# A change to a kernel

A Trainium2 kernel in Tile. Each change is traced through the code before it is run; then its result is given, and at the end why.

## The inputs

From the reference program:

~~~python
kernel_name = 'mk_conv_preact_d2_conv_nchw256_27b024'
~~~

The reference program's inputs, by name, type and shape:

~~~text
x: float32 [8, 256, 64, 64]
L0_conv_w1: float32 [32, 256]
L0_conv_b1: float32 [32]
L0_conv_w2: float32 [32, 256]
L0_conv_b2: float32 [32]
L0_conv_w3: float32 [256, 256]
L0_conv_b3: float32 [256]
L0_conv_bn1_g: float32 [320]
L0_conv_bn1_b: float32 [320]
L0_conv_bn1_m: float32 [320]
L0_conv_bn1_v: float32 [320]
L0_conv_cw1: float32 [32, 320]
L0_conv_bn2_g: float32 [32]
L0_conv_bn2_b: float32 [32]
L0_conv_bn2_m: float32 [32]
L0_conv_bn2_v: float32 [32]
L0_conv_cw2: float32 [288, 32]
L0_conv_cb2: float32 [288]
L1_conv_Wq: float32 [256, 256]
L1_conv_bq: float32 [256]
L1_conv_Wk: float32 [256, 256]
L1_conv_bk: float32 [256]
L1_conv_Wv: float32 [256, 256]
L1_conv_bv: float32 [256]
L1_conv_Wp: float32 [64, 2]
L1_conv_bp: float32 [64]
L1_conv_Wfc: float32 [2304, 256]
L1_conv_w1: float32 [256, 1, 3, 3]
L1_conv_w2: float32 [256, 1, 3, 3]
L1_conv_rate1: float32 []
L1_conv_rate2: float32 []
~~~

## The kernel

This version passes the check below. Parts that the changes do not touch are left out, as marked.

~~~python
from contextlib import ExitStack
import numpy as np
import concourse.bass as bass
import concourse.tile as tile
from concourse import mybir
from concourse.masks import make_identity
from concourse._compat import with_exitstack
F32 = mybir.dt.float32
BF16 = mybir.dt.bfloat16
AF = mybir.ActivationFunctionType
ALU = mybir.AluOpType
AX = mybir.AxisListType
PSUM = bass.MemoryType.PSUM
DRAM = bass.MemoryType.DRAM
P = 128
C = 256
NCT = C // P
H = W = 64
HW = H * W
R = 8
BAND = R * W
NB = H // R
GN_EPS = 1e-5
BN_EPS = 1e-5
REL = 32
KK = 9
NQR = P // REL
SR = R // NQR
SHARE = C // REL
PIECE = SR * W
RUN = (SR - 1) * (W + 2) + W
TG = 2, 3
HP = W + 2
HR = R + 2
HEADS = 4
HD = C // HEADS
KA = 7
PAD = KA // 2
WP = W + 2 * PAD
TQ = 8
NT = W // TQ
NQ = TQ * TQ
RP = R + 2 * PAD
KW = TQ + 2 * PAD
NKEY = KW * KW
CHUNK = R * KW
NPROB = 2 * CHUNK
NEG = -1.0e30
AHEAD = NB + 4
AHEAD0 = AHEAD + NB + 1
STEPS = NCT * NT // 2
TAPS_AT = (1, 2, 3, 4, 5), (0, 2, 4)
PRODUCTS_AT = ((1, 2),) * 5, ((7, 14, 10), (9, 17, 13), (12, 20, 16))
CB3, CBQ, CBK, CBP, CWP0, CWP1, CW1, CW2, CBV = 0, 1, 2, 3, 4, 5, 6, 15, 24
NCHAN = 25
PG, PB, PM, PV, PB21, PG2, PB2, PM2, PV2, PCB2 = 0, 3, 6, 9, 12, 13, 14, 15, 16, 17
NPAR = 26
RLOC, RR1, RR2 = 0, WP, WP + 1
NROW = WP + 2
def taps(first, last, i, j):
    r0, r1 = max(first, 1 - i), min(last, H + 1 - i)
    return r0, r1, max(0, 1 - j), min(W, W + 1 - j)
@with_exitstack
def conv_layers_kernel(ctx: ExitStack, tc: tile.TileContext, ins: dict, out: bass.AP):
    nc = tc.nc
    x_in = ins["x"]
    B = x_in.shape[0]
    const = ctx.enter_context(tc.tile_pool(name="const", bufs=1))
    def x_tile(use, b, i):
        bufs = {"xs": 1, "xc": 2, "xr": 2}[use]
        return w0.tile([P, NCT, BAND], F32, tag=use, name=f"{use}_{b}_{i}", bufs=bufs)
    def load_x(b, i, use, t=None):
        t = x_tile(use, b, i) if t is None else t
        nc.sync.dma_start(
            out=t, in_=x_in[b].rearrange("(t p) n -> p t n", p=P)[:, :, i * BAND : (i + 1) * BAND]
        )
        return t
    late = []
    def load(name, shape, src=None, now=True):
        t = const.tile(shape, F32, name=f"c_{name}")
        late.append(lambda: nc.scalar.dma_start(out=t, in_=ins[name] if src is None else src))
        if now:
            late.pop()()
        return t
    gmat = load("gmat", [P, P])
    par = load("par", [P, NPAR])
# ... lines 87 to 95 left out
    wk = load("wk", [P, NCT, C], ins["wk"].rearrange("(t p) n -> p t n", p=P), now=False)
    wv = load("wv", [P, NCT, C], ins["wv"].rearrange("(t p) n -> p t n", p=P), now=False)
    wfc_in = ins["wfc"].rearrange("(t p) k n -> p t k n", p=P)
    wfc = load("wfc", [P, NCT, KK - 1, C], wfc_in[:, :, : KK - 1], now=False)
    ident = const.tile([P, P], F32, name="ident")
    make_identity(nc, ident)
    mask = load("mask", [P, NKEY], now=False)
    probs = [const.tile([P, 2, NPROB], F32, name=f"prob_{i}") for i in range(3)]
    x3n = [const.tile([P, R, HP], F32, name=f"x3n_{ct}") for ct in range(NCT)]
    h2n = [const.tile([P, SR, HP], F32, name=f"h2n_{i}") for i in range(2)]
    for t in probs + x3n + h2n:
        nc.gpsimd.memset(t, 0.0)
    def rstd_(out_, var, eps):
        nc.vector.tensor_scalar(out_, var, eps, None, ALU.add)
        nc.scalar.activation(out_, out_, AF.Sqrt)
        nc.vector.reciprocal(out_, out_)
    bn1s = const.tile([P, 3], F32, name="bn1s")
    bn1b = const.tile([P, 3], F32, name="bn1b")
    bn2s = const.tile([P, 1], F32, name="bn2s")
    bn2b = const.tile([P, 1], F32, name="bn2b")
# ... lines 116 to 123 left out
    bq = const.tile([P, NCT], F32, name="bq")
    for ct in range(NCT):
        nc.vector.tensor_scalar(bq[:, ct : ct + 1], chan[:, ct, CBQ : CBQ + 1], HD**-0.5, None, ALU.mult)
    rate1, rate2 = rowp[:, RR1 : RR1 + 1], rowp[:, RR2 : RR2 + 1]
    bv = const.tile([P, NCT], F32, name="bv")
    for ct in range(NCT):
        nc.vector.tensor_mul(bv[:, ct : ct + 1], chan[:, ct, CBV : CBV + 1], rate1)
    loc = rowp[:, RLOC : RLOC + WP]
    pecol = const.tile([P, W], F32, name="pecol")
    perow = const.tile([P, WP], F32, name="perow")
    nc.vector.tensor_scalar(
        pecol, loc[:, PAD : PAD + W], chan[:, 0, CWP0 : CWP0 + 1], chan[:, 0, CBP : CBP + 1], ALU.mult, ALU.add
    )
    nc.vector.tensor_scalar(perow, loc, chan[:, 0, CWP1 : CWP1 + 1], None, ALU.mult)
    stat = ctx.enter_context(tc.tile_pool(name="stat", bufs=2))
    w0 = ctx.enter_context(tc.tile_pool(name="l0", bufs=2))
    w1 = ctx.enter_context(tc.tile_pool(name="l1", bufs=2))
    ps = ctx.enter_context(tc.tile_pool(name="ps", bufs=1, space=PSUM))
    dram = ctx.enter_context(tc.tile_pool(name="dram", bufs=3 * NB, space=DRAM))
    def layer1_loads():
        last = w1.tile([P, NCT, 1, C], F32, tag="oc", name="last")
        for f in late:
            f()
        nc.scalar.dma_start(out=last, in_=wfc_in[:, :, KK - 1 :])
        def first():
            nc.vector.tensor_scalar(wv, wv, rate1, None, ALU.mult)
        def difference(kt):
            nc.vector.tensor_sub(wfc[:, kt], wfc[:, kt], last[:, kt].to_broadcast([P, KK - 1, C]))
        return [first, lambda: difference(0), lambda: difference(1)]
    class Image:
        def __init__(self):
            self.x2, self.x3, self.x3q, self.xg, self.xc, self.x1 = {}, {}, {}, {}, {}, {}
            self.yp, self.vc, self.vt, self.xr, self.pe = {}, {}, {}, {}, {}
            self.qb, self.kb, self.hid, self.sums = {}, {}, {}, {}
    images = [Image() for b in range(B)]
    place, later = [0], []
    def after(n, f):
        later.append((place[0] + n, f))
    def advance():
        place[0] += 1
        ready = [f for p, f in later if p <= place[0]]
        later[:] = [d for d in later if d[0] > place[0]]
        for f in ready:
            f()
    def gn_affine(sts, means, name, done):
        n = len(sts)
        mv = stat.tile([P, n, 2], F32, name=f"mv_{name}", tag=f"mv{n}")
        for ct, st in enumerate(sts):
            nc.vector.bn_aggr(mv[:, ct, :], st)
        mean, var = mv[:, :, 0], mv[:, :, 1]
        gm, d, sc, bi = (stat.tile([P, n], F32, name=f"{v}_{name}", tag=f"{v}{n}") for v in ("gm", "d", "sc", "bi"))
        def group_means(v, k):
            pg = ps.tile([P, n], F32, name=f"pg_{name}_{k}", tag="gen", bufs=4)
            nc.tensor.matmul(pg, means, v, start=True, stop=True)
            return pg
        def a1():
            pg = group_means(mean, 0)
            after(2, lambda: a2(pg))
        def a2(pg):
            nc.vector.tensor_copy(gm, pg)
            for ct in range(n):
                c = slice(ct, ct + 1)
                nc.vector.tensor_scalar(d[:, c], pg[:, c], mean[:, c], None, ALU.subtract)
                nc.vector.tensor_scalar(d[:, c], d[:, c], d[:, c], var[:, c], ALU.mult, ALU.add)
            after(5, a3)
        def a3():
            pg = group_means(d, 1)
            after(2, lambda: a4(pg))
        def a4(pg):
            nc.vector.tensor_scalar(sc, pg, GN_EPS, None, ALU.add)
            after(2, a5)
        def a5():
            nc.scalar.activation(sc, sc, AF.Sqrt)
            after(4, a6)
        def a6():
            nc.vector.reciprocal(sc, sc)
            for ct in range(n):
                c = slice(ct, ct + 1)
                nc.vector.tensor_scalar(bi[:, c], gm[:, c], sc[:, c], -1.0, ALU.mult, ALU.mult)
            done(sc, bi)
        after(3, a1)
    def first_stats(b, i, use="xs", t=None, n=9):
        im = images[b]
        if i == 0:
            im.st0 = stat.tile([P, NCT, NB, 6], F32, tag="st", name=f"st0_{b}")
        x = load_x(b, i, use, t)
        def take():
            for ct in range(NCT):
                nc.vector.bn_stats(im.st0[:, ct, i, :], x[:, ct, :])
        after(n, take)
        return x
    def scaled_weights(b):
        im = images[b]
        def scale(sc, bi):
            im.w12s = w0.tile([P, NCT, 2 * REL], F32, tag="w12s", name=f"w12s_{b}", bufs=1)
            im.w3s = w0.tile([P, NCT, C], F32, tag="w3s", name=f"w3s_{b}", bufs=1)
            for kt in range(NCT):
                nc.scalar.activation(im.w12s[:, kt], w12[:, kt], AF.Copy, scale=sc[:, kt : kt + 1])
                nc.scalar.activation(im.w3s[:, kt], w3[:, kt], AF.Copy, scale=sc[:, kt : kt + 1])
            after(5, lambda: through(bi))
        def through(bi):
            pb = ps.tile([P, 1 + NCT], F32, tag="gen", name=f"pb_{b}", bufs=4)
            for m, to, w in ((0, 0, w12), (0, 64, w12), (1, 0, w3[:, :, :P]), (2, 0, w3[:, :, P:])):
                for kt in range(NCT):
                    nc.tensor.matmul(
                        pb[to : to + w.shape[2], m : m + 1], w[:, kt], bi[:, kt : kt + 1],
                        start=(kt == 0), stop=(kt == NCT - 1),
                    )
            after(2, lambda: biases(pb))
        def biases(pb):
            im.bias = w0.tile([P, 1 + NCT], F32, tag="bias", name=f"bias_{b}")
            nc.vector.tensor_add(im.bias[:, 0:1], pb[:, 0:1], par[:, PB21 : PB21 + 1])
            for ct in range(NCT):
                nc.vector.tensor_add(
                    im.bias[:, 1 + ct : 2 + ct], pb[:, 1 + ct : 2 + ct], chan[:, ct, CB3 : CB3 + 1]
                )
        gn_affine([im.st0[:, ct] for ct in range(NCT)], gmat, f"a{b}", scale)
    def small_maps(b, i, home):
        im = images[b]
        p12 = home[:, 2 * P :].rearrange("p (r c) -> p r c", r=R // 2)
        for kt in range(NCT):
            for u in range(2):
                nc.tensor.matmul(
                    p12[64 * u : 64 * u + 64], im.w12s[:, kt, :],
                    im.xc[i][:, kt, u * BAND // 2 : (u + 1) * BAND // 2],
                    start=(kt == 0), stop=(kt == NCT - 1),
                )
        return lambda: write_maps(b, i, p12)
    def write_maps(b, i, p12):
        im = images[b]
        t = im.x2[i] = w0.tile([P, HR, W], F32, tag="x2", name=f"x2_{b}_{i}", bufs=2)
        bias = im.bias
        for u in range(2):
            r, o = u * R // 2, 64 * u
            for q, (dst, src) in enumerate(((1, 0), (0, 0), (0, 1))):
                n = W - (q != 1)
                nc.scalar.activation(
                    t[32 * q : 32 * q + 32, r + 1 : r + 1 + R // 2, dst : dst + n],
                    p12[o : o + 32, :, src : src + n], AF.Identity, bias=bias[o : o + 32, 0:1],
                )
            nc.scalar.activation(
# ... lines 265 to 275 left out
    def value_maps(b, i, mt):
        im = images[b]
        if mt == 0:
            im.x3[i] = dram.tile([C, R, HP], F32, tag="x3", name=f"x3_{b}_{i}")
        p3 = ps.tile([P, BAND], F32, tag="gen", name=f"p3_{b}_{i}_{mt}", bufs=4)
        for kt in range(NCT):
# ... lines 282 to 288 left out
    def pieces(v, q):
        return v.rearrange("(g s) n -> g s n", s=SHARE)[:, :, q * PIECE : (q + 1) * PIECE]
    def values_by_group(b, i):
        im = images[b]
        t = im.x3q[i] = w0.tile([P, SHARE, SR + 2, HP], F32, tag="x3q", name=f"x3q_{b}_{i}", bufs=2)
# ... lines 294 to 306 left out
    def x_by_group(b, i, alone):
        tag, pool = ("ex", w1) if alone else ("xg", w0)
        t = pool.tile([P, SHARE, SR, W], F32, tag=tag, name=f"xg_{b}_{i}", bufs=3 if alone else 2)
        images[b].xg[i] = t
        for q in range(NQR):
            nc.sync.dma_start(
                out=t[q * REL : (q + 1) * REL].rearrange("p s r c -> p s (r c)"), in_=pieces(x_in[b][:, i * BAND : (i + 1) * BAND], q)
            )
    def hidden_maps(b, i, alone):
        im = images[b]
        hids = []
        h2 = h2n[i % 2][:, :, :W]
        def hidden(t):
            n = P if t == 0 else 96
            hid = w0.tile([P, R, W], F32, tag="hid", name=f"hid_{b}_{i}_{t}", bufs=2)
            nc.scalar.activation(
                hid[:n], im.x2[i][:n, t : t + R, :], AF.Relu, bias=bn1b[:n, t : t + 1], scale=bn1s[:n, t : t + 1]
            )
            hids.append(hid)
        def conv(home, first, last, start, stop):
            ph = home[:, 2 * P : 3 * P].rearrange("p (r c) -> p r c", r=SR)
            for t in range(first, last):
                n = P if t == 0 else 96
                for q in range(NQR):
                    nc.tensor.matmul(
                        ph[q * REL : (q + 1) * REL], c1[:n, t], hids[t][:n, q * SR : (q + 1) * SR],
                        start=(t == start), stop=(t == stop),
                    )
            return ph
        def relu(v):
            nc.scalar.activation(h2, v, AF.Relu, bias=bn2b, scale=bn2s)
        def one(home):
            ph = conv(home, 0, 2, 0, 1)
            after(1, lambda: hidden(2))
            after(2, lambda: nc.scalar.copy(h2, ph))
        def two(home):
            ph = conv(home, 2, 3, 2, 2)
            after(1, lambda: nc.vector.tensor_add(h2, ph, h2))
            after(3, lambda: relu(h2))
        hidden(0)
        after(3 if alone else 5, lambda: hidden(1))
        if alone:
            home = ps.tile([P, 4 * P], F32, tag="acc", name=f"ph_{b}_{i}")
            after(7, lambda: conv(home, 0, 2, 0, 2))
            after(8, lambda: hidden(2))
            after(12, lambda: after(4, lambda ph=conv(home, 2, 3, 0, 2): relu(ph)))
        return [two, one]
    def tap_weights(b, i, u, alone, at):
        im = images[b]
        first, n = TG[alone] * u, min(TG[alone], KK - TG[alone] * u)
        pw = ps.tile([P, n, SR * HP], F32, tag="gen", name=f"pw_{b}_{i}_{u}", bufs=4)
        for j in range(n):
            nc.tensor.matmul(
                pw[:, j], c2[:, first + j], h2n[i % 2].rearrange("p r c -> p (r c)"), start=True, stop=True
            )
        def product(j):
            k = first + j
            if alone and j == n - 1:
                prod = w1.tile([P, NCT, RP, W], F32, tag="yp", name=f"prod_{b}_{i}_{k}", bufs=3)
                prod = prod.rearrange("p t r c -> p (t r c)")[:, : SHARE * SR * HP]
                prod = prod.rearrange("p (s n) -> p s n", s=SHARE)
            else:
                prod = w0.tile([P, SHARE, SR * HP], F32, tag="prod", name=f"prod_{b}_{i}_{k}", bufs=2)
            at = k // 3 * HP + k % 3
            nc.vector.scalar_tensor_tensor(
                prod[:, :, :RUN], pw[:, j, :RUN].unsqueeze(1).to_broadcast([P, SHARE, RUN]),
                par[:, PCB2 + k : PCB2 + k + 1],
                im.x3q[i].rearrange("p s r c -> p s (r c)")[:, :, at : at + RUN], ALU.add, ALU.mult,
            )
            if alone and j == n - 1:
                after(9, lambda: gather(prod))
            else:
                nc.gpsimd.tensor_add(im.xg[i], im.xg[i], rows(prod))
            if k == KK - 2 + (not alone):
                if alone:
                    after(13, combine)
                after(14 if alone else 7, take)
        def rows(v):
            return v.rearrange("p s (r c) -> p s r c", c=HP)[..., :W]
        def gather(prod):
            if u == 0:
                im.part = score_tile(f"sum_{b}_{i}").rearrange("p t (s r c) -> p t s r c", r=SR, c=W)
            for t in range(2):
                nc.tensor.matmul(
                    im.part[:, t], ident, rows(prod)[:, t * SHARE // 2 : (t + 1) * SHARE // 2],
                    start=(u == 0), stop=(u == KK // n - 1),
                )
        def combine():
            x = im.xg[i].rearrange("p s r c -> p (s r c)")
            nc.vector.tensor_add(x, im.part.rearrange("p t s r c -> p (t s r c)"), x)
        def take():
            x = im.xg[i]
            if i == 0:
                im.st1 = stat.tile([P, 2 * NB, 6], F32, tag="st1", name=f"st1_{b}")
            for t in range(2):
                v = x[:, t * SHARE // 2 : (t + 1) * SHARE // 2].rearrange("p s r c -> p (s r c)")
                nc.vector.bn_stats(im.st1[:, 2 * i + t, :], v)
            t = im.x1[i] = dram.tile([C, BAND], F32, tag="x1", name=f"x1_{b}_{i}")
            for q in range(NQR):
                v = x[q * REL : (q + 1) * REL].rearrange("p s r c -> p s (r c)")
                nc.sync.dma_start(out=pieces(t, q), in_=v)
        for j in range(n):
            after(at[j], lambda j=j: product(j))
    def norm_rows(b):
        im = images[b]
        def keep(sc, bi):
            both = stat.tile([P, 2], F32, name=f"both_{b}", tag="both")
            nc.vector.tensor_copy(both[:, 0:1], sc)
            nc.vector.tensor_copy(both[:, 1:2], bi)
            after(3, lambda: by_channel(both))
        def by_channel(both):
            pg = ps.tile([P, NCT, 2], F32, tag="gen", name=f"pgc_{b}", bufs=4)
            for ct in range(NCT):
                nc.tensor.matmul(pg[:, ct], gc[:, ct], both, start=True, stop=True)
            after(2, lambda: take(pg))
        def take(pg):
            im.aff = stat.tile([P, NCT, 2], F32, name=f"aff_{b}", tag="aff")
            nc.vector.tensor_copy(im.aff, pg)
        gn_affine([im.st1], gq, f"b{b}", keep)
    def load_rows(b, i):
        im = images[b]
        yp = im.yp[i] = w1.tile([P, NCT, RP, W], F32, tag="yp", name=f"yp_{b}_{i}", bufs=3)
        x1 = {j: im.x1[j].rearrange("(t p) (r c) -> p t r c", p=P, r=R) for j in range(max(i - 1, 0), min(i + 2, NB))}
        for ct in range(NCT):
            nc.sync.dma_start(out=yp[:, ct, PAD : PAD + R], in_=x1[i][:, ct])
            if i:
                nc.sync.dma_start(out=yp[:, ct, :PAD], in_=x1[i - 1][:, ct, R - PAD :])
            if i < NB - 1:
                nc.sync.dma_start(out=yp[:, ct, PAD + R :], in_=x1[i + 1][:, ct, :PAD])
    def normalise(b, i, ct):
        im = images[b]
        v = im.yp[i][:, ct, PAD if i == 0 else 0 : PAD + R if i == NB - 1 else RP]
        nc.scalar.activation(v, v, AF.Identity, bias=im.aff[:, ct, 1:2], scale=im.aff[:, ct, 0:1])
    def strided(v, at, *dims):
        return bass.AP(v.tensor, v.offset + at, [v.ap[0], *dims])
    def values(b, j, ct):
        im = images[b]
        vc = im.vc[j, ct] = w1.tile([P, NT, CHUNK], F32, tag="vc", name=f"vc_{b}_{j}_{ct}")
        pv = ps.tile([P, R, W], F32, tag="gen", name=f"pv_{b}_{j}_{ct}", bufs=4)
        yp, first, nr = im.yp[min(j, NB - 1)], 0, R
        if j == 0:
            first, nr = PAD, R - PAD
        if j == NB:
            first, nr = R - 1, PAD + 1
        for kt in range(NCT):
            nc.tensor.matmul(
                pv[:, :nr], wv[:, kt, ct * P : (ct + 1) * P], yp[:, kt, first : first + nr],
                start=(kt == 0), stop=(kt == NCT - 1),
            )
        def windows(to, at, n):
            src, dst, a, z = (W, n), (KW, n), at * W, to * KW
            nc.scalar.copy(
                strided(vc, z + CHUNK, (CHUNK, NT - 2), dst, (1, KW)),
                strided(pv, a + TQ - PAD, (TQ, NT - 2), src, (1, KW)),
            )
            far, m = (NT - 1) * CHUNK, KW - PAD
            nc.scalar.copy(
                strided(vc, z + PAD, (far - PAD, 2), dst, (1, m)), strided(pv, a, (W - m, 2), src, (1, m))
            )
            for d in range(1, PAD + 1):
                nc.scalar.copy(
                    strided(vc, z + PAD - d, (far + m - 1 - PAD + 2 * d, 2), dst),
                    strided(pv, a + d, (W - 1 - 2 * d, 2), src),
                )
        def reflect(to, at):
            nc.scalar.copy(vc[:, :, to * KW : (to + 1) * KW], vc[:, :, at * KW : (at + 1) * KW])
        if j == NB:
            windows(0, 1, PAD)
            windows(2 * PAD - 1, 0, 1)
            for d in range(1, PAD):
                reflect(PAD - 1 + d, PAD - 1 - d)
        elif j:
            windows(0, 0, R)
        else:
            windows(PAD, 0, R - PAD)
            for d in range(1, PAD + 1):
                reflect(PAD - d, PAD + d)
    def value_tile(b, j, u):
        im = images[b]
        n = min(R, WP - j * R) * KW
        pvt = ps.tile([CHUNK, 2, C], F32, tag="gen", name=f"pvt_{b}_{j}_{u}", bufs=4)
        for g in range(2):
            for ct in range(NCT):
                nc.tensor.transpose(pvt[:n, g, ct * P : (ct + 1) * P], im.vc[j, ct][:, 2 * u + g, :n], ident)
        vt = im.vt[j, u] = w1.tile([CHUNK, 2, C], F32, tag="vt", name=f"vt_{b}_{j}_{u}", bufs=9)
        nc.scalar.copy(vt[:n], pvt[:n])
    def new_keys(i):
        return 2 * PAD if i else PAD, PAD + R if i == NB - 1 else KW
    def position(b, i):
        first, last = new_keys(i)
        n, a = last - first, i * R + first
        pe = images[b].pe[i] = w1.tile([P, KW - PAD, W], F32, tag="pe", name=f"pe_{b}_{i}", bufs=1)
        nc.gpsimd.tensor_add(
            pe[:, :n],
            pecol.unsqueeze(1).to_broadcast([P, n, W]),
            perow[:, a : a + n].unsqueeze(2).to_broadcast([P, n, W]),
        )
    def queries(b, i, ct):
        im = images[b]
        nm = f"{b}_{i}_{ct}"
        kb = im.kb[i, ct] = w1.tile([P, KW, WP], F32, tag="kb", name=f"kb_{nm}", bufs=3)
        if i:
            nc.gpsimd.tensor_copy(kb[:, : 2 * PAD], im.kb[i - 1, ct][:, R:])
        qb = im.qb[i, ct] = w1.tile([P, NT, TQ, TQ], F32, tag="qb", name=f"qb_{nm}")
        pq = ps.tile([P, R, W], F32, tag="gen", name=f"pq_{nm}", bufs=4)
        for kt in range(NCT):
            nc.tensor.matmul(
                pq, wq[:, kt, ct * P : (ct + 1) * P], im.yp[i][:, kt, PAD : PAD + R],
                start=(kt == 0), stop=(kt == NCT - 1),
            )
        nc.scalar.activation(
            qb.rearrange("p t r c -> p r t c"), pq.rearrange("p r (t c) -> p r t c", c=TQ),
            AF.Identity, bias=bq[:, ct : ct + 1], scale=HD**-0.5,
        )
    def keys(b, i, ct):
        im = images[b]
        first, last = new_keys(i)
        kb, pe = im.kb[i, ct], im.pe[i]
        bk = chan[:, ct, CBK : CBK + 1]
        pieces = []
        for a in range(first, last, R):
            n = min(R, last - a)
            pk = ps.tile([P, R, W], F32, tag="gen", name=f"pk_{b}_{i}_{ct}_{a}", bufs=4)
            for kt in range(NCT):
                nc.tensor.matmul(
                    pk[:, :n], wk[:, kt, ct * P : (ct + 1) * P], im.yp[i][:, kt, a : a + n],
                    start=(kt == 0), stop=(kt == NCT - 1),
                )
            pieces.append((a, n, pk))
        def finish():
            for a, n, pk in pieces:
                nc.vector.scalar_tensor_tensor(
                    kb[:, a : a + n, PAD : PAD + W], pk[:, :n], bk, pe[:, a - first : a - first + n],
                    ALU.add, ALU.add,
                )
                for d in range(1, PAD + 1):
                    src = (W, n), (W - 1 - 2 * d, 2)
                    nc.vector.scalar_tensor_tensor(
                        strided(kb, a * WP + PAD - d, (WP, n), (W - 1 + 2 * d, 2)), strided(pk, d, *src), bk,
                        strided(pe, (a - first) * W + d, *src), ALU.add, ALU.add,
                    )
            if i in (0, NB - 1):
                after(2, reflect)
        def reflect():
            for d in range(1, PAD + 1):
                to, at = (PAD - d, PAD + d) if i == 0 else (last - 1 + d, last - 1 - d)
                nc.scalar.copy(kb[:, to], kb[:, at])
        return finish
    half = [slice(0, HD), slice(HD, P)]
    turn = [0]
    def score_tile(nm):
        return ps.tile([P, 2, 512], F32, tag="sco", name=f"sco_{nm}")
    def scores(b, i, ct, m, sco):
        im = images[b]
        qb, kb = im.qb[i, ct], im.kb[i, ct]
        for t in range(2):
            for h in range(2):
                c0 = (2 * m + t) * TQ
                nc.tensor.matmul(
                    score_of(sco, h, m)[half[t]], qb[half[h], 2 * m + t].rearrange("p r c -> p (r c)"),
                    kb[half[h], :, c0 : c0 + KW], start=True, stop=True,
                )
    def score_of(sco, h, m):
        return sco[:, h, m % 2 * NKEY : (m % 2 + 1) * NKEY]
    def masked(nm, m, sco):
        prob = probs[turn[0] % len(probs)]
        turn[0] += 1
        nmax = w1.tile([P, 2], F32, tag="nmax", name=f"nmax_{nm}", bufs=4)
        for h in range(2):
            nc.vector.tensor_tensor_reduce(
                prob[:, h, :NKEY], score_of(sco, h, m), mask, -1.0, 3.0e38, ALU.add, ALU.min, nmax[:, h : h + 1]
            )
        return prob, nmax
    def exponentials(nm, prob, nmax):
        tot = w1.tile([P, 2], F32, tag="tot", name=f"tot_{nm}", bufs=4)
        for h in range(2):
            nc.scalar.activation(
                prob[:, h, :NKEY], prob[:, h, :NKEY], AF.Exp, bias=nmax[:, h : h + 1], scale=-1.0,
                accum_out=tot[:, h : h + 1],
            )
        return tot
    def probabilities(prob, tot):
        nc.vector.reciprocal(tot, tot)
        for h in range(2):
            nc.scalar.activation(prob[:, h, :NKEY], prob[:, h, :NKEY], AF.Copy, scale=tot[:, h : h + 1])
    def transposed(nm, prob):
        ptp = ps.tile([CHUNK, 2, 2, P], F32, tag="gen", name=f"ptp_{nm}", bufs=4)
        for h in range(2):
            for ch in range(2):
                nc.tensor.transpose(ptp[:, h, ch], prob[:, h, ch * CHUNK : (ch + 1) * CHUNK], ident)
        pt = w1.tile([CHUNK, 2, 2, P], F32, tag="pt", name=f"pt_{nm}")
        nc.scalar.copy(pt, ptp)
        return pt
    def weighted_values(b, i, ct, m, pt, po):
        im = images[b]
        po = po[:, m % 2]
        for t in range(2):
            for ch in range(2):
                n = min(R, WP - (i + ch) * R) * KW
                for h in range(2):
# ... lines 607 to 611 left out
                    )
        return po
    def small_tile(nm):
        return ps.tile([P, 4 * P], F32, tag="small", name=f"small_{nm}")
    def weigh_steps(steps, home):
        po = home[:, : 2 * P].rearrange("p (s r c) -> p s r c", s=2, r=R)
        return [(a, weighted_values(*a, pt, po)) for a, pt in steps]
    def add_values(b, i, ct, m, po):
        x = images[b].xr[i][:, ct].rearrange("p (r c) -> p r c", r=R)[:, :, 2 * m * TQ : 2 * (m + 1) * TQ]
        nc.vector.scalar_tensor_tensor(x, po, bv[:, ct : ct + 1], x, ALU.add, ALU.add)
    def depthwise_begin(b, i, ct):
        im = images[b]
        r0 = i * R
        nm = f"{b}_{i}_{ct}"
        yp = im.yp[i]
        lo, hi = (r0 + 1 if i else 0), min(r0 + R + 1, H)
        hid = im.hid[i, ct] = w1.tile([P, R + 2, W], F32, tag="hid1", name=f"hid1_{nm}", bufs=3)
        if i:
            nc.scalar.copy(hid[:, 0:2], im.hid[i - 1, ct][:, R : R + 2])
        for ra0, rb0 in ((lo, lo + 1), (lo + 1, hi)) if i == 0 else ((lo, hi),):
            acc = ps.tile([P, R, W], F32, tag="acc", name=f"acc1_{nm}_{ra0}")
            nc.scalar.activation(
                acc[:, : rb0 - ra0], yp[:, ct, PAD + ra0 - r0 : PAD + rb0 - r0], AF.Copy,
                scale=chan[:, ct, CW1 + 4 : CW1 + 5],
            )
            def tap(k, acc=acc, ra0=ra0, rb0=rb0):
                ra, rb, ca, cb = taps(ra0, rb0, k // 3, k % 3)
                o = acc[:, ra - ra0 : rb - ra0, ca:cb]
                dr, dc = k // 3 - 1 + PAD - r0, k % 3 - 1
                nc.vector.scalar_tensor_tensor(
                    o, yp[:, ct, ra + dr : rb + dr, ca + dc : cb + dc],
                    chan[:, ct, CW1 + k : CW1 + k + 1], o, ALU.mult, ALU.add,
                )
            def relu(acc=acc, ra0=ra0, rb0=rb0):
                nc.scalar.activation(hid[:, ra0 - r0 + 1 : rb0 - r0 + 1, :], acc[:, : rb0 - ra0], AF.Relu)
            ks = [k for k in range(KK) if k != 4 and taps(ra0, rb0, k // 3, k % 3)[0] < taps(ra0, rb0, k // 3, k % 3)[1]]
            if rb0 < hi:
                for k in ks:
                    tap(k)
                relu()
        return [lambda k=k: tap(k) for k in ks], relu
    def depthwise_middle(b, i, ct):
        r0 = i * R
        hid = images[b].hid[i, ct]
        acc = ps.tile([P, R, W], F32, tag="acc", name=f"acc2_{b}_{i}_{ct}")
        nc.scalar.activation(acc, hid[:, 1 : R + 1, :], AF.Copy, scale=chan[:, ct, CW2 + 4 : CW2 + 5])
        def tap(k):
            ra, rb, ca, cb = taps(r0, r0 + R, k // 3, k % 3)
            o = acc[:, ra - r0 : rb - r0, ca:cb]
            dr, dc = k // 3 - r0, k % 3 - 1
            nc.vector.scalar_tensor_tensor(
                o, hid[:, ra + dr : rb + dr, ca + dc : cb + dc],
                chan[:, ct, CW2 + k : CW2 + k + 1], o, ALU.mult, ALU.add,
            )
        return [lambda k=k: tap(k) for k in range(KK) if k != 4], acc
    def depthwise_end(b, i, ct, acc):
        oc = w1.tile([P, BAND], F32, tag="oc", name=f"oc_{b}_{i}_{ct}")
        nc.scalar.activation(oc, acc.rearrange("p r c -> p (r c)"), AF.Copy, scale=rate2)
        return oc
    def branch_weights(b, i, ct, m, j, ex):
        pf = ps.tile([P, R, W], F32, tag="gen", name=f"pf_{b}_{i}_{ct}_{m}_{j}", bufs=4)
        for kt in range(NCT):
            nc.tensor.matmul(
                pf, wfc[:, kt, 2 * m + j, ct * P : (ct + 1) * P],
                images[b].yp[i][:, kt, PAD : PAD + R],
                start=(kt == 0), stop=(kt == NCT - 1),
            )
        nc.scalar.activation(ex[:, j].rearrange("p (r c) -> p r c", r=R), pf, AF.Exp)
    def dynamic_sum(b, i, ct, ex, oc):
        tot = w1.tile([P, BAND], F32, tag="tots", name=f"tot_{b}_{i}_{ct}", bufs=1)
        xr = images[b].xr[i]
        engine = nc.vector if (b, i, ct) == (B - 1, NB - 1, NCT - 1) else nc.gpsimd
        engine.tensor_add(tot, ex[:, 1], ex[:, 0])
        engine.tensor_scalar(tot, tot, 1.0, 1.0e37, ALU.add, ALU.min)
        rec = w1.tile([P, BAND // 2], F32, tag="rec", name=f"rec_{b}_{i}_{ct}", bufs=1)
        def quotient(u):
            v = tot[:, u * BAND // 2 : (u + 1) * BAND // 2]
            nc.vector.reciprocal(rec, v)
            after(1, lambda: engine.tensor_mul(v, v, rec))
        def weigh():
            engine.tensor_mul(oc, oc, tot)
            engine.tensor_add(xr[:, ct], xr[:, ct], oc)
            if ct == NCT - 1:
                after(6, store)
        def store():
            nc.sync.dma_start(
                out=out[b].rearrange("(t p) n -> p t n", p=P)[:, :, i * BAND : (i + 1) * BAND], in_=xr
            )
        after(9, lambda: quotient(0))
        after(13, lambda: quotient(1))
        after(15, weigh)
    def beside(g, s):
        b, i = divmod(g, NB)
        bn, inx = divmod(g + 1, NB)
        mid, end = [], []
        early = i in (0, NB - 1)
        if g >= 0:
            if s == 2 - early:
                mid.append(lambda: queries(b, i, 1))
            if s == 3 - early:
                mid.append(lambda: keys(b, i, 1))
        early = inx in (0, NB - 1)
        if 0 <= g + 1 < B * NB:
            if s == 5 - early:
                mid.append(lambda: position(bn, inx))
            if s == 6 - early:
                mid.append(lambda: queries(bn, inx, 0))
            if s == 7 - early:
                mid.append(lambda: keys(bn, inx, 0))
        if g >= 0 and i < NB - 1:
            if s in (4, 5):
                mid.append(lambda: values(b, i + 2, s - 4))
            if s in (6, 7):
                end.append(lambda: value_tile(b, i + 2, s - 6))
        if g > 0 and i and s in (0, 1):
            mid.append(lambda: value_tile(b, i + 1, s + 2))
        if i == NB - 1 and 0 <= b + 1 < B:
            if s in (4, 5):
                mid.append(lambda: values(b + 1, 0, s - 4))
            if s in (6, 7):
                end.append(lambda: value_tile(b + 1, 0, 2 * s - 12))
                end.append(lambda: value_tile(b + 1, 0, 2 * s - 11))
        if g >= 0 and i == 0:
            if s == 0:
                mid += [lambda: values(b, 1, 0), lambda: values(b, 1, 1)]
                end.append(lambda: value_tile(b, 1, 0))
            if s in (1, 2):
                mid.append(lambda: value_tile(b, 1, 2 * s - 1))
            if s == 1:
                end.append(lambda: value_tile(b, 1, 2))
        nxt = [(b, i + 2, 0)] if g >= 0 and i + 2 < NB else []
        if i == NB - 1 and 0 <= b + 1 < B:
            nxt = [(b + 1, 0, 0), (b + 1, 1, 1)]
        for bb, ii, d in nxt:
            if s == d:
                end.append(lambda bb=bb, ii=ii: load_rows(bb, ii))
            if s in (d + 1, d + 2):
                end.append(lambda bb=bb, ii=ii, d=d: normalise(bb, ii, s - d - 1))
        alone = g < 0
        if 0 <= g + AHEAD < B * NB:
            bq_, iq = divmod(g + AHEAD, NB)
            if alone and s == 0:
                mid.append(lambda: small_maps(bq_, iq, small_tile(f"{bq_}_{iq}"))())
            if s == (2 if alone else 0):
                (mid if alone else end).append(lambda: value_maps(bq_, iq, 0))
            if s == (3 if alone else 1):
                mid.append(lambda: value_maps(bq_, iq, 1))
        if 0 <= g + AHEAD - 1 < B * NB and s == (2 if alone else 1):
            bh, ih = divmod(g + AHEAD - 1, NB)
            def hidden():
                parts = hidden_maps(bh, ih, alone)
                if not alone:
                    convs.extend(parts)
            end.append(hidden)
        if 0 <= g + AHEAD - 2 < B * NB and s in TAPS_AT[g < -1]:
            u = TAPS_AT[g < -1].index(s)
            end.append(
                lambda: tap_weights(*divmod(g + AHEAD - 2, NB), u, g < -1, PRODUCTS_AT[g < -1][u])
            )
        return mid, end
    def steer(g, s):
        b, i = divmod(g, NB)
        if s == (2 if g >= 0 else 3) and i == NB - 2 and 0 <= b + 1 < B:
            norm_rows(b + 1)
        n = g + AHEAD + 1
        if s == 2 and n % NB == 0 and 0 < n < B * NB:
            scaled_weights(n // NB)
        if s == (3 if g < -1 else 7) and g + AHEAD0 < B * NB:
            first_stats(*divmod(g + AHEAD0, NB), n=40 if g < -1 else 9)
        if s == 5 and 0 <= g + 1 < B * NB:
            bn, inx = divmod(g + 1, NB)
            xr = images[bn].xr[inx] = x_tile("xr", bn, inx)
            nc.sync.dma_start(out=xr, in_=images[bn].x1[inx].rearrange("(t p) n -> p t n", p=P))
        if s == (0 if g < 0 else 4) and 0 <= g + 1 + AHEAD < B * NB:
            bn, inx = divmod(g + 1 + AHEAD, NB)
            if inx not in images[bn].xc:
                images[bn].xc[inx] = load_x(bn, inx, "xc")
        if s == 5 and 0 <= g - 1 + AHEAD < B * NB:
            values_by_group(*divmod(g - 1 + AHEAD, NB))
        if s == 4 and 0 <= g - 1 + AHEAD < B * NB:
            x_by_group(*divmod(g - 1 + AHEAD, NB), g < -2)
    with tc.manual_schedule():
        for i, use in enumerate(("xc", "xc", "xr", "xr", "xs", None, None, None)):
            t = None
            if use is None:
                t = w1.tile([P, NCT, RP, W], F32, tag="yp", name=f"x_{i}", bufs=3)
                t = t.rearrange("p t r c -> p t (r c)")[:, :, :BAND]
            x = first_stats(0, i, use, t)
            if use == "xc":
                images[0].xc[i] = x
            advance()
        for r in range(NB, AHEAD0 - AHEAD):
            first_stats(*divmod(r, NB))
        for _ in range(10):
            advance()
        scaled_weights(0)
        for _ in range(32):
            advance()
        for n, f in enumerate(layer1_loads()):
            after(4 * STEPS * (3 + n), f)
        pending, before, conv, convs = [], None, None, []
        for g in range(-AHEAD, B * NB):
            b, i = divmod(g, NB)
            for s in range(STEPS):
                ct, m = divmod(s, NT // 2)
                mid, end = beside(g, s)
                steer(g, s)
                if g >= 0:
                    nm = f"{b}_{i}_{ct}_{m}"
                    weighted = []
                    if m % 2 == 0:
# ... lines 823 to 826 left out
                        weighted, pending = weigh_steps(pending, small), []
                        if s == 0 and g + AHEAD < B * NB:
                            mid.append(small_maps(*divmod(g + AHEAD, NB), small))
                        if s in (4, 6) and convs:
                            convs.pop()(small)
                        if before is not None:
                            pending.append((before[:-1], transposed(nm, before[-1])))
                    prob, nmax = masked(nm, m, sco)
                    for a, po in weighted:
# ... lines 836 to 838 left out
                if g >= 0:
                    ex, exb = w1.tile([P, 2, BAND], F32, tag="ex", name=f"ex_{nm}", bufs=3), ex if m else None
                    branch_weights(b, i, ct, m, 0, ex)
                    if m % 2:
                        pending.append((before[:-1], transposed(nm, before[-1])))
                    if m in (0, 2):
                        todo = list(conv[0])
# ... lines 846 to 877 left out
        for last in (before, None):
# ... lines 879 to 881 left out
        for _ in range(40):
            advance()
def _layout(inputs):
# ... lines 885 to 889 left out
    def branch(v):
        o = np.zeros((P, 3) + v.shape[1:], f)
        u = v[REL:].reshape((REL, 3, 3) + v.shape[1:])
        o[:96] = np.moveaxis(u, 2, 0).reshape((96, 3) + v.shape[1:])
        o[96:, 0] = v[:REL]
        return o
    arr["c1"] = branch(a["a_cw1"].T)
    quarter = np.tile(np.eye(REL, dtype=f) / NQR, (NQR, 1))
    arr["gq"] = np.tile(quarter, (1, NQR))
    arr["gc"] = np.repeat(quarter, SHARE, axis=1).reshape(P, NCT, P)
    par = np.zeros((P, NPAR), f)
    for at, n in ((PG, "g"), (PB, "b"), (PM, "m"), (PV, "v")):
        par[:, at : at + 3] = branch(a[f"a_bn1_{n}"])
    par[:, PB21] = np.concatenate([a["a_b2"], a["a_b1"]] * 2)
    for at, n in ((PG2, "g"), (PB2, "b"), (PM2, "m"), (PV2, "v")):
        par[:, at] = np.tile(a[f"a_bn2_{n}"], NQR)
    par[:, PCB2 : PCB2 + KK] = np.tile(a["a_cb2"].reshape(REL, KK), (NQR, 1))
# ... lines 907 to 916 left out
    chan[:, CBP] = np.tile(a["b_bp"], HEADS)
    chan[:, CWP0 : CWP0 + 2] = np.tile(a["b_Wp"], (HEADS, 1))
# ... lines 919 to 932 left out
    arr["mask"] = np.tile(np.where(inside, 0.0, NEG).astype(f), (2, 1))
    return {n: np.ascontiguousarray(v) for n, v in arr.items()}
def kernel(**inputs):
# ... lines 936 to 939 left out
    aps = {
        n: nc.dram_tensor(f"in_{n}", a.shape, mybir.dt.from_np(a.dtype), kind="ExternalInput").ap()
# ... lines 942 to 944 left out
    out = nc.dram_tensor("out_x", shape, F32, kind="ExternalOutput").ap()
# ... lines 946 to 950 left out
~~~

## The check

Each version is built for the chip and then run in the instruction-level simulator with its race detector on. The run must end, and the outputs must be finite and agree with the reference within bounds. A version can fail by a data race, a semaphore race, a deadlock, NaN or inf, wrong values, a read of memory that it has not written, or a refusal by the build. The simulator fills memory that was never written with NaN and refuses most reads of bytes that still belong to an earlier tile. Tile gives a tile its slot at its first write; tiles of one tag take their slots in the order in which the code first writes them, while other ready work may be reordered; a deadlock over slots is found when the kernel is built. The race detector takes semaphore waits and drains, with what follows from them, as order. Queue order serves between TensorE's matmuls and transposes, except in the row-tile case below; on another engine it does not order a compute instruction's write after an earlier compute instruction's read, whatever the distance. It also counts as data races, when nothing orders them, two engines on one PSUM bank and 32-partition quadrant, reads included; two matmuls from different row tiles of one tiling mode into one bank and quadrant; and two Pool instructions in which different Q7 cores both read or both write the same 16 partitions, the cores being counted from each operand's start partition. A wait on an engine's compute instruction covers its earlier compute instructions. Most reads of SBUF or PSUM bytes last written under another tensor's name are refused, padding included.

## Change 1, to the kernel above

~~~diff
--- before.py
+++ after.py
@@ -153,7 +153,7 @@
     class Image:
         def __init__(self):
             self.x2, self.x3, self.x3q, self.xg, self.xc, self.x1 = {}, {}, {}, {}, {}, {}
-            self.yp, self.vc, self.vt, self.xr, self.pe = {}, {}, {}, {}, {}
+            self.yp, self.vc, self.vd, self.vt, self.xr, self.pe = {}, {}, {}, {}, {}, {}
             self.qb, self.kb, self.hid, self.sums = {}, {}, {}, {}
     images = [Image() for b in range(B)]
     place, later = [0], []
@@ -439,57 +439,70 @@
         nc.scalar.activation(v, v, AF.Identity, bias=im.aff[:, ct, 1:2], scale=im.aff[:, ct, 0:1])
     def strided(v, at, *dims):
         return bass.AP(v.tensor, v.offset + at, [v.ap[0], *dims])
-    def values(b, j, ct):
-        im = images[b]
-        vc = im.vc[j, ct] = w1.tile([P, NT, CHUNK], F32, tag="vc", name=f"vc_{b}_{j}_{ct}")
-        pv = ps.tile([P, R, W], F32, tag="gen", name=f"pv_{b}_{j}_{ct}", bufs=4)
-        yp, first, nr = im.yp[min(j, NB - 1)], 0, R
+    def value_rows(j):
+        first, last = (PAD, R) if j == 0 else (0, R) if j < NB else (R - 1, R + PAD)
+        return first, last, first if j < NB else 0
+    def values(b, j, half):
+        im = images[b]
+        if half == 0:
+            im.vc[j] = w1.tile([P, R // 2, C], F32, tag="vc", name=f"vc_{b}_{j}", bufs=1)
+        vc, yp = im.vc[j], im.yp[min(j, NB - 1)]
+        first, last, _ = value_rows(j)
+        pv = ps.tile([P, 2, C], F32, tag="gen", name=f"pv_{b}_{j}_{half}", bufs=4)
+        done = []
+        for g in range(2):
+            r = first + 4 * half + 2 * g
+            n = min(2, last - r) * W
+            if n <= 0:
+                break
+            for kt in range(NCT):
+                nc.tensor.matmul(
+                    pv[:n, g], yp[:, kt, r : r + n // W].rearrange("p r c -> p (r c)"), wv[:, kt],
+                    start=(kt == 0), stop=(kt == NCT - 1),
+                )
+            done.append(n)
+        def take():
+            if len(set(done)) == 1:
+                nc.scalar.copy(vc[: done[0], 2 * half : 2 * half + len(done)], pv[: done[0], : len(done)])
+            else:
+                for g, n in enumerate(done):
+                    nc.scalar.copy(vc[:n, 2 * half + g], pv[:n, g])
+        return take
+    def store_values(b, j):
+        im = images[b]
+        vc = im.vc[j]
+        vd = im.vd[j] = dram.tile([R, WP, C], F32, tag="v", name=f"vd_{b}_{j}")
+        first, last, at = value_rows(j)
+        count = [(last - first + 1 - p) // 2 for p in range(2)]
+        for p in range(2):
+            to = vd[at + p : at + p + 2 * count[p] - 1 : 2, PAD : PAD + W]
+            nc.sync.dma_start(out=to.rearrange("u c n -> c u n"), in_=vc[p * W : (p + 1) * W, : count[p]])
+        for d in range(1, PAD + 1):
+            for to, c in ((PAD - d, d), (PAD + W - 1 + d, W - 1 - d)):
+                if count[0] == count[1]:
+                    o = vd[at : at + 2 * count[0], to].rearrange("(u p) n -> p u n", p=2)
+                    nc.sync.dma_start(out=o, in_=vc[c : c + W + 1 : W, : count[0]])
+                else:
+                    for p in range(2):
+                        o = vd[at + p : at + p + 2 * count[p] - 1 : 2, to : to + 1].rearrange("u c n -> c u n")
+                        nc.sync.dma_start(out=o, in_=vc[p * W + c : p * W + c + 1, : count[p]])
+    def value_tile(b, j, u):
+        im = images[b]
+        vd = im.vd[j]
+        vt = im.vt[j, u] = w1.tile([CHUNK, 2, C], F32, tag="vt", name=f"vt_{b}_{j}_{u}", bufs=12)
         if j == 0:
-            first, nr = PAD, R - PAD
-        if j == NB:
-            first, nr = R - 1, PAD + 1
-        for kt in range(NCT):
-            nc.tensor.matmul(
-                pv[:, :nr], wv[:, kt, ct * P : (ct + 1) * P], yp[:, kt, first : first + nr],
-                start=(kt == 0), stop=(kt == NCT - 1),
-            )
-        def windows(to, at, n):
-            src, dst, a, z = (W, n), (KW, n), at * W, to * KW
-            nc.scalar.copy(
-                strided(vc, z + CHUNK, (CHUNK, NT - 2), dst, (1, KW)),
-                strided(pv, a + TQ - PAD, (TQ, NT - 2), src, (1, KW)),
-            )
-            far, m = (NT - 1) * CHUNK, KW - PAD
-            nc.scalar.copy(
-                strided(vc, z + PAD, (far - PAD, 2), dst, (1, m)), strided(pv, a, (W - m, 2), src, (1, m))
-            )
-            for d in range(1, PAD + 1):
-                nc.scalar.copy(
-                    strided(vc, z + PAD - d, (far + m - 1 - PAD + 2 * d, 2), dst),
-                    strided(pv, a + d, (W - 1 - 2 * d, 2), src),
+            runs = [(PAD, PAD, R - PAD)] + [(PAD - d, PAD + d, 1) for d in range(1, PAD + 1)]
+        elif j < NB:
+            runs = [(0, 0, R)]
+        else:
+            runs = [(0, 1, PAD)] + [(PAD - 1 + d, PAD - d, 1) for d in range(1, PAD + 1)]
+        for to, at, n in runs:
+            for g in range(2):
+                c0 = (2 * u + g) * TQ
+                nc.sync.dma_start(
+                    out=vt[to * KW : (to + n) * KW, g].rearrange("(r c) n -> c r n", c=KW),
+                    in_=vd[at : at + n, c0 : c0 + KW].rearrange("r c n -> c r n"),
                 )
-        def reflect(to, at):
-            nc.scalar.copy(vc[:, :, to * KW : (to + 1) * KW], vc[:, :, at * KW : (at + 1) * KW])
-        if j == NB:
-            windows(0, 1, PAD)
-            windows(2 * PAD - 1, 0, 1)
-            for d in range(1, PAD):
-                reflect(PAD - 1 + d, PAD - 1 - d)
-        elif j:
-            windows(0, 0, R)
-        else:
-            windows(PAD, 0, R - PAD)
-            for d in range(1, PAD + 1):
-                reflect(PAD - d, PAD + d)
-    def value_tile(b, j, u):
-        im = images[b]
-        n = min(R, WP - j * R) * KW
-        pvt = ps.tile([CHUNK, 2, C], F32, tag="gen", name=f"pvt_{b}_{j}_{u}", bufs=4)
-        for g in range(2):
-            for ct in range(NCT):
-                nc.tensor.transpose(pvt[:n, g, ct * P : (ct + 1) * P], im.vc[j, ct][:, 2 * u + g, :n], ident)
-        vt = im.vt[j, u] = w1.tile([CHUNK, 2, C], F32, tag="vt", name=f"vt_{b}_{j}_{u}", bufs=9)
-        nc.scalar.copy(vt[:n], pvt[:n])
     def new_keys(i):
         return 2 * PAD if i else PAD, PAD + R if i == NB - 1 else KW
     def position(b, i):
@@ -718,27 +731,20 @@
                 mid.append(lambda: queries(bn, inx, 0))
             if s == 7 - early:
                 mid.append(lambda: keys(bn, inx, 0))
-        if g >= 0 and i < NB - 1:
-            if s in (4, 5):
-                mid.append(lambda: values(b, i + 2, s - 4))
-            if s in (6, 7):
-                end.append(lambda: value_tile(b, i + 2, s - 6))
-        if g > 0 and i and s in (0, 1):
-            mid.append(lambda: value_tile(b, i + 1, s + 2))
+        made = [(b, i + 2, 4)] if g >= 0 and i < NB - 1 else []
         if i == NB - 1 and 0 <= b + 1 < B:
-            if s in (4, 5):
-                mid.append(lambda: values(b + 1, 0, s - 4))
-            if s in (6, 7):
-                end.append(lambda: value_tile(b + 1, 0, 2 * s - 12))
-                end.append(lambda: value_tile(b + 1, 0, 2 * s - 11))
-        if g >= 0 and i == 0:
-            if s == 0:
-                mid += [lambda: values(b, 1, 0), lambda: values(b, 1, 1)]
-                end.append(lambda: value_tile(b, 1, 0))
-            if s in (1, 2):
-                mid.append(lambda: value_tile(b, 1, 2 * s - 1))
-            if s == 1:
-                end.append(lambda: value_tile(b, 1, 2))
+            made = [(b + 1, 0, 4), (b + 1, 1, 6)]
+        for bb, j, d in made:
+            if s in (d, d + 1) and (j < NB or s == d):
+                mid.append(lambda bb=bb, j=j, d=d: values(bb, j, s - d))
+            if s == d + 1:
+                end.append(lambda bb=bb, j=j: store_values(bb, j))
+            if s == 7 and d == 4:
+                for u in range(NT // 2):
+                    end.append(lambda bb=bb, j=j, u=u: value_tile(bb, j, u))
+        if g >= 0 and i == 0 and s in (0, 1, 3):
+            for u in {0: (0,), 1: (1, 2), 3: (3,)}[s]:
+                end.append(lambda u=u: value_tile(b, 1, u))
         nxt = [(b, i + 2, 0)] if g >= 0 and i + 2 < NB else []
         if i == NB - 1 and 0 <= b + 1 < B:
             nxt = [(b + 1, 0, 0), (b + 1, 1, 1)]
~~~

### Trace

1. Hunks in order.
 - `Image` gains the dict `vd`.
 - `values(b, j, half)` now makes V with positions on partitions. `vc` becomes `[P, 4, 256]` with `bufs=1`, and `pv` is `[P, 2, 256]` on tag `gen`.
 - `store_values` is new: sync DMAs from `vc` to the DRAM tile `vd`, tag `v`, shape `[8, 70, 256]`.
 - `value_tile` becomes sync DMAs from `vd` to `vt`, whose bufs go from 9 to 12. The PE transposes and ScalarE window copies go.
 - `beside` reschedules `values`, `store_values` and `value_tile`.

2. `values` matmul. The stationary operand is `yp[:, kt, r : r+2]` flattened, [128, 128]. The moving operand is `wv[:, kt]`, [128, 256]. The output `pv[:n, g]` is 256 fp32, and two g make 2 KiB, one bank. Does the second g's `start=True` spoil g=0? It clears the bits over the bank, but group g=0 has ended by then. The Trainium skill's PSUM page says bits are cleared and data are kept, so this closes.

3. Row counts.
 - j=0: `value_rows` gives (3, 8, 3). Half 0 takes r=3 and r=5 with n=128. Half 1 takes r=7 with n=64, then breaks. `done=[64]` writes `vc[:64, 2:3]`.
 - j=1..7: (0, 8, 0), four blocks of 128.
 - j=8: (7, 11, 0), r=7 and r=9. Half 1 is skipped by `j < NB or s == d`.
 
 These rows equal the old `first`/`nr` rows: 5, 8 and 4.

4. `store_values`.
 - For j=0, `count` is [3, 2]. The destination slices are 3:8:2 and 4:7:2, and partitions 64..127 of block 2 are never read. For the others it is [4, 4], and for j=8 [2, 2].
 - Columns 3..66 come from the main copy, 2, 1, 0 and 67, 68, 69 from the d loop, so all 70 are filled.
 - The source `vc[c : c + W + 1 : W]` steps partitions by 64, but in its leading dim.
 - Reflections: d=1 puts image column 1 at 2 and image column 62 at 67, which is right.

5. Does `take` precede `store_values` in the trace? `values` returns `take` from a `mid` entry, as `keys` returns `finish`. Lines 846 to 877, which call these, are left out, so this is not judged.

6. `vc` with one slot. In the g=-1 band, j=0 uses s=4,5 and its stores are traced at s=5; j=1 takes the slot at s=6. The write waits for reads already traced, so no cycle shows.

7. `vt` slots. Each j has four tiles, and band i reads j=i and j=i+1. At s=7 the tiles of i+2 make twelve, taking the slots of i-1. At an image change `vt(1,0)` at s=0 takes the slot of the previous image's row 7, u=0, last weighed at s=6. The tiles u=1,2 come at s=1 and u=3 at s=3, after their readers are traced. No slot deadlock shows.

8. `value_tile` runs. For j=0: (3,3,5), (2,4,1), (1,5,1), (0,6,1). For j=8: (0,1,3), (3,2,1), (4,1,1), (5,0,1). Both match the removed `windows`/`reflect` values.

9. Is the destination legal? `vt[to * KW : (to + n) * KW, g].rearrange("(r c) n -> c r n", c=KW)` with n=8 has dim 0 of 14 partitions at step 1, then a dim of 8 stepping 14 partitions, then 256 elements. It is an SBUF-side DMA pattern whose second dim steps whole partitions. The Trainium skill's DMA page says the partition comes from dim 0 only, and later steps run inside that partition's row, landing in unrelated bytes. Its example is exactly a `(k p) f -> p k f` view. Taken so, partitions 14..111 of `vt` would stay unwritten and other tiles would be overwritten. The old code wrote `vt` by `nc.scalar.copy(vt[:n], pvt[:n])`, with no such dim. The fault is real; whether the builder refuses it or the run meets it is not shown.

10. Space. `vc` goes from 2 × 3584 = 7168 to 4096. `vt` goes from 9 × 2048 = 18432 to 24576. Net +3072 bytes per partition, which calls for a total (32-byte padding).
 - const: gmat 512, par 128, w12 512, w3 2048, chan 224, c1 384, c2 4608, gq 512, gc 1024, rowp 288, wq/wk/wv 6144, wfc 16384, ident 512, mask 800, probs 5376, x3n 4224, h2n 1088, bn tiles 128, bq/bv 64, pecol 256, perow 288. Sum 45504. The shapes on the nine left-out load lines are taken from their uses.
 - l0: xs 4096, xc 8192, xr 8192, w12s 512, w3s 2048, bias 64, x2 5120, x3q 16896, xg 8192, hid 4096, prod 8448. Sum 65856.
 - l1 after: yp 21504, vc 4096, vt 24576, pe 2816, kb 11808, qb 4096, nmax and tot 256, pt 4096, hid1 7680, oc 4096, ex 12288, tots 2048, rec 1024. Sum 100384.
 - stat: st 768, st1 768, mv 128, the eight affine tags 512, both and aff 128. Sum 2304.
 
 The total is 214048; before the change it was 210976.

11. Limit. The Trainium skill's SBUF page gives 224 KiB less 16 KiB of descriptor scratch, about 208 KiB = 212992 bytes. The old kernel fits with 2016 spare; the new one is over by 1056. Any tile on left-out lines only adds. The margin is thin, and the limit is stated as approximate.

12. Ranking. The allocation overflow comes at the build, before any instruction runs. The partition-stepping DMA destination is second: a build refusal, or unwritten `vt` partitions read by the weighted-value matmuls. The forecast is that the build refuses the kernel for lack of SBUF space, with a read of unwritten `vt` as the alternative.

Verdict before the run: the build refuses it (chance of passing: 14 in 100).

### Result

The version was refused by the build.

~~~text
ValueError: Not enough space for pool "l1" with 98.03125 kb per partition, max_allocated=0 in MemoryType.SB. There was 96.84375 kb per partition left
  Pool allocated at kernel.py:140
  line 953, in kernel: conv_layers_kernel(tc, aps, out)
~~~

## Trying a fix

Steps 10 and 11 found this: the refused 98.03125 kb is step 10's 100384 bytes, against 99168 (96.84375 kb) left, so `l1` lacks 1216. Eleven `vt` slots free 2048, and `vt(1,2)` is moved later; step 9's partition-stepping destination is mended too.

~~~diff
--- before.py
+++ after.py
@@ -490,5 +490,5 @@
         im = images[b]
         vd = im.vd[j]
-        vt = im.vt[j, u] = w1.tile([CHUNK, 2, C], F32, tag="vt", name=f"vt_{b}_{j}_{u}", bufs=12)
+        vt = im.vt[j, u] = w1.tile([CHUNK, 2, C], F32, tag="vt", name=f"vt_{b}_{j}_{u}", bufs=11)
         if j == 0:
             runs = [(PAD, PAD, R - PAD)] + [(PAD - d, PAD + d, 1) for d in range(1, PAD + 1)]
@@ -500,8 +500,8 @@
             for g in range(2):
                 c0 = (2 * u + g) * TQ
-                nc.sync.dma_start(
-                    out=vt[to * KW : (to + n) * KW, g].rearrange("(r c) n -> c r n", c=KW),
-                    in_=vd[at : at + n, c0 : c0 + KW].rearrange("r c n -> c r n"),
-                )
+                for r in range(n):
+                    nc.sync.dma_start(
+                        out=vt[(to + r) * KW : (to + r + 1) * KW, g], in_=vd[at + r, c0 : c0 + KW]
+                    )
     def new_keys(i):
         return 2 * PAD if i else PAD, PAD + R if i == NB - 1 else KW
@@ -744,5 +744,5 @@
                     end.append(lambda bb=bb, j=j, u=u: value_tile(bb, j, u))
         if g >= 0 and i == 0 and s in (0, 1, 3):
-            for u in {0: (0,), 1: (1, 2), 3: (3,)}[s]:
+            for u in {0: (0,), 1: (1,), 3: (2, 3)}[s]:
                 end.append(lambda u=u: value_tile(b, 1, u))
         nxt = [(b, i + 2, 0)] if g >= 0 and i + 2 < NB else []
~~~

`l1` falls to 96.03125 kb, leaving 832 bytes. At s=7 the live `vt` tiles are three of row i and four each of i+1 and i+2: eleven. `vt(1,2)` at s=3 follows the read of the old row 7, u=3, weighed at s=2, and precedes its own use at s=4. Row-wise copies name 14 consecutive partitions. The main risk is the left-out caller of `take`: if it runs after `store_values`, unwritten `vc` is read. Chance of passing: 70 in 100.

The patched version passed the check.

The pass confirms that the smaller "l1" fits; the patched version was not run on a chip. The patch cures the fault for the check. It gives up one `vt` slot, `vt(1,2)` moves from s=1 to s=3, and a multi-row copy becomes several. The count of eleven live tiles and the readings "weighed at s=2" and "its own use at s=4" rest partly on left-out lines. No hunk was tested alone. Staggering `value_tile` with nine slots is another place, untried.

## Why change 1 failed

The rule comes from the message: a pool must fit in what the other pools leave. Step 11 gives the total behind it, about 208 KiB usable per partition. Before the change, nine `vt` slots kept "l1" within that remainder, even with two `vc` slots of 3584 bytes each. Fewer slots cure the sum, but the kernel then builds only if no last reader of a tile that gives up its slot waits, directly or through other work, for the new tile.

On a chip. The build refuses this version, so no program exists and nothing reaches a chip.

The trace in hindsight. The forecast was right, and for the true cause: step 10's sum for "l1" decided it, and step 11 drew the right conclusion.

Step 11 is false in two numbers: "over by 1056" is 1216, and "2016 spare" is 1856. Both are 160 bytes out. Step 10's figures for the other pools rest partly on left-out lines and step 11's limit on an approximate figure, so the 160 cannot be placed.

Step 9's second fault, the destination `rearrange("(r c) n -> c r n", c=KW)`, was never run. The patched version does not have it: it writes one row of `KW` partitions per DMA. Step 5's doubt about `take` rested on left-out lines. The refusal did not settle it; the patched version leaves that order as it was and passes, so the check found no fault in it.

To carry over. When a change alters `bufs` or a tile's shape in an SBUF pool while SBUF is nearly full, add the padded bytes per partition of every SBUF pool open at the same time against the usable size, and treat a shrinking neighbour tag as only part of the balance. When `bufs` is then lowered, recheck which earlier tile's slot each new tile takes.
